# A change to a kernel

A Trainium2 kernel in raw Bass. Each change is traced through the code before it is run; then its result is given, and at the end why.

## The inputs

From the reference program:

~~~python
kernel_name = 'mk_metaformer_d2_conv_nhwc1024_r4_06e03b'
~~~

The reference program's inputs, by name, type and shape:

~~~text
x: float32 [16, 16, 16, 256]
L0_conv_t: float32 [16]
L0_conv_weights1: float32 [16, 16, 16, 2]
L0_conv_ke_weights: float32 [4, 8, 32]
L0_conv_ke_bias: float32 [1, 1, 32]
L0_ffn_router_w: float32 [8, 256]
L0_ffn_gate_w: float32 [8, 512, 256]
L0_ffn_up_w: float32 [8, 512, 256]
L0_ffn_down_w: float32 [8, 256, 512]
L1_conv_entry_w: float32 [3, 3, 256, 128]
L1_conv_entry_s: float32 [128]
L1_conv_entry_b: float32 [128]
L1_conv_vqk_w: float32 [128, 16]
L1_conv_vqk_s: float32 [16]
L1_conv_vqk_b: float32 [16]
L1_conv_hqk_w: float32 [128, 16]
L1_conv_hqk_s: float32 [16]
L1_conv_hqk_b: float32 [16]
L1_conv_val_w: float32 [128, 128]
L1_conv_val_s: float32 [128]
L1_conv_val_b: float32 [128]
L1_conv_vca_w0: float32 [128, 32]
L1_conv_vca_wh: float32 [4, 32, 32]
L1_conv_vca_we: float32 [32, 128]
L1_conv_hca_w0: float32 [128, 32]
L1_conv_hca_wh: float32 [4, 32, 32]
L1_conv_hca_we: float32 [32, 128]
L1_conv_end_w: float32 [128, 128]
L1_conv_end_s: float32 [128]
L1_conv_end_b: float32 [128]
L1_conv_il_w: float32 [256, 128]
L1_conv_il_s: float32 [128]
L1_conv_il_b: float32 [128]
L1_ffn_w_router: float32 [8, 256]
L1_ffn_w1_stack: float32 [8, 256, 256]
L1_ffn_w2_stack: float32 [8, 256, 256]
L1_ffn_ws1: float32 [512, 256]
L1_ffn_ws2: float32 [256, 512]
~~~

## The kernel

This version passes the check below. Parts that the changes do not touch are left out, as marked.

~~~python
from contextlib import ExitStack
import numpy as np
import concourse.bass as bass
from concourse import mybir
ALU = mybir.AluOpType
ACT = mybir.ActivationFunctionType
AX_X = mybir.AxisListType.X
F32 = mybir.dt.float32
I32 = mybir.dt.int32
HALF = mybir.dt.float32r
P = 128
IMAGES, ROWS, COLS, C = 16, 16, 16, 256
TOKENS = IMAGES * ROWS * COLS
TILES = TOKENS // P
KC = C // P
HALVES = TILES // IMAGES
ROWS_T = ROWS // HALVES
MODES = 16
E = 8
# ... lines 20 to 23 left out
SLOT_TILES = (2 * TOKENS // P + E - 1 + 3) // 4 * 4
ROUND_T = 4
AHEAD = 2
CHUNKS, CHUNK_T = 4, 8
RING = 2
# ... lines 29 to 31 left out
def constants():
    parts = {}
# ... lines 34 to 37 left out
    parts["dft"] = dft.reshape(KC, P, 2 * MODES).transpose(1, 0, 2).reshape(P, -1)
    twice = np.where(m == 0, 1.0, 2.0)
    idft = np.concatenate([twice * np.cos(angle), -twice * np.sin(angle) * (m > 0)], 1).T / C
    parts["idft"] = np.tile(idft, (4, 1))
# ... lines 42 to 48 stand in the diff
    parts["ones"] = np.ones((P, P))
    j = np.arange(2 * MODES)
    freq = np.exp(-np.log(10000.0).astype(np.float32) * (j % MODES).astype(np.float32) / np.float32(MODES))
    parts["freq"] = np.pad(freq[:, None], ((0, P - 2 * MODES), (0, 0)))
    parts["phase"] = np.pad(np.where(j >= MODES, np.pi / 2, 0.0)[:, None], ((0, P - 2 * MODES), (0, 0)))
# ... lines 54 to 62 left out
    for name, a in parts.items():
        a = np.asarray(a, np.float32)
        kind = "konst_mix" if name in ("dft", "idft", "freq", "phase", "head", "row_of") else "konst_attn" if name[:5] == "same_" else "konst"
# ... lines 66 to 69 left out
class Chain:
    def __init__(self, eng, sem):
        self.eng, self.sem, self.n = eng, sem, 0
    def __call__(self, ins):
        ins.then_inc(self.sem, 1)
        self.n = self.n + 1
        self.eng.wait_ge(self.sem, self.n)
def build(nc, A, out, upto=4):
    _, where = constants()
    ctx = ExitStack()
    with ctx:
        live = []
        def sem(name):
            live.append(nc.alloc_semaphore(name=name))
            return live[-1]
# ... lines 85 to 88 left out
        def sb(name, shape, dt=F32, on=ctx):
            return on.enter_context(nc.sbuf_tensor(name, shape, dt))
        def pb(name, width, on=ctx):
            return on.enter_context(nc.psum_tensor(name, [P, width], F32))
        konst = {}
        def place_tables(kind, on=ctx):
            konst[kind] = sb(f"{kind}_sb", [P, sum(w for k, _, w in where.values() if k == kind)], on=on)
        place_tables("konst")
        def K(name, parts=P):
            kind, at, w = where[name]
# ... lines 99 to 105 stand in the diff
        rstds = sb("rstds", [P, TILES])
        twice_mean = sb("twice_mean", [P, CHUNK_T])
        var_eps = sb("var_eps", [P, CHUNK_T])
        sqrt_v = sb("sqrt_v", [P, CHUNK_T])
        rstd = sb("rstd", [P, CHUNK_T])
# ... lines 111 to 118 stand in the diff
        up0 = sb("up0", [P, E * KC * I0], on=moe0)
        loads = {n: nc.alloc_semaphore(name=f"loaded_{n}") for n in ("konst", "x_first", "x", "spectral", "router0", "w0", "router1", "conv", "attn")}
        def x_tile(j, width=C, n=1):
            return x_res[:, bass.ds(j * C, n * C)]
# ... lines 123 to 130 left out
        def split_weights(tag, stage, parts):
            step = stage[0].shape[1]
            s_in = [sem(f"{tag}_stage_in{b}") for b in range(RING)]
            s_high, s_low = sem(f"{tag}_high"), sem(f"{tag}_low")
            pieces = [(src, high, low, slice(at, at + step)) for src, high, low in parts for at in range(0, high.shape[1], step)]
            def split(pool):
                def load(n):
                    src, _, _, cols = pieces[n]
                    pool.dma_start(stage[n % RING][:, :], src[:, cols]).then_inc(s_in[n % RING], 16)
                for n in range(RING):
                    load(n)
                for n, (_, high, low, cols) in enumerate(pieces):
                    pool.wait_ge(s_in[n % RING], (n // RING + 1) * 16)
# ... lines 144 to 150 left out
        def layer_norm(dve, chain, s, eps, add=None, between=None, after=None):
# ... lines 152 to 215 left out
        def copy_transposes(act, s, xT, bankT, used):
            def copies(c):
                for i in range(CHUNK_T // HALVES):
# ... lines 219 to 221 left out
                    nc.scalar.activation(xT[i % RING][:, :], bankT[i % RING][:, :], ACT.Copy).then_inc(s["copied"], 1)
# ... lines 223 to 234 left out
        def router(tag, w_router, load, split=None):
            on = ExitStack()
            with on:
                s = {n: sem(f"{tag}_{n}") for n in ("var", "sqrt", "xn", "transposed", "copied", "logits", "chain", "shifted",
                                                    "exp", "totals", "bases", "begun", "filled")}
                s_one_hot, s_spread, s_equal = ([sem(f"{tag}_{n}{k}") for k in range(2)] for n in ("one_hot", "spread", "equal"))
                s["stored"] = [sem(f"{tag}_stored{b}") for b in range(RING)]
                xT = [sb(f"{tag}_xT{b}", [P, KC * HALVES * P], on=on) for b in range(RING)]
# ... lines 243 to 253 stand in the diff
                ends = sb(f"{tag}_ends", [P, E], on=on)
                offset = sb(f"{tag}_offset", [P, E], on=on)
                pos = sb(f"{tag}_pos", [P, 2 * TILES], on=on)
# ... lines 257 to 262 stand in the diff
                BATCH = 4
                at_row = [[sb(f"{tag}_at_row{k}{b}", [P, BATCH * P], HALF, on=on) for b in range(RING)] for k in range(2)]
                at_tile = [[sb(f"{tag}_at_tile{k}{b}", [P, BATCH * SLOT_TILES], HALF, on=on) for b in range(RING)] for k in range(2)]
                block = on.enter_context(nc.Block())
                @block.sync
                def _(sp):
                    rows = h_dram.rearrange("(j p) c -> p j c", p=P)
                    for b in range(RING):
                        sp.sem_inc(s["stored"][b], 16)
                    with sp.Fori(0, IMAGES // RING) as q:
                        for b in range(RING):
                            n = q * RING + b
                            sp.wait_ge(s["xn"], n + 1)
                            sp.dma_start(rows[:, bass.ds(n * HALVES, HALVES), :],
                                         xn[b][:, :].rearrange("p (h c) -> p h c", c=C)).then_inc(s["stored"][b], 16)
                    for b in range(RING):
                        sp.wait_ge(s["stored"][b], IMAGES // RING * 16 + 16)
# ... lines 280 to 284 left out
                def _(pool):
                    if split is not None:
                        split(pool)
                    with pool.Fori(0, TILES // BATCH // RING) as q:
                        for b in range(RING):
                            n = q * RING + b
                            for k in range(2):
                                pool.wait_ge(s_equal[k], n + 1)
                                pool.sem_inc(s["begun"], 1)
                                nc.gpsimd.tensor_tensor(table(at_tile[k][b]), table(at_tile[k][b]).bitcast(F32), tokens(token, n * BATCH, SLOT_TILES),
                                                        ALU.mult).then_inc(s_one_hot[k], 1)
                @block.scalar
                def _(act):
                    act.sem_inc(s["copied"], RING)
                    layer_norm_sqrt(act, s, 0)
                    copy_transposes(act, s, xT, bankT, "logits")
                    act.wait_ge(s["shifted"], 1)
                    nc.scalar.activation(work[:, :], prob[:, :], ACT.Exp).then_inc(s["exp"], 1)
                @block.tensor
                def _(pe):
                    pe.sem_inc(s["transposed"], RING)
                    pe.sem_inc(s["logits"], RING)
                    for k in range(2):
                        pe.sem_inc(s_spread[k], RING)
                    pe.wait_ge(loads[load], 16)
# ... lines 310 to 323 left out
                    nc.tensor.matmul(sums_ps[:, 0:E], K("before"), totals, start=True, stop=True)
                    nc.tensor.matmul(sums_ps[:, E:2 * E], K("ones"), totals, start=True, stop=True).then_inc(s["bases"], 1)
                    nc.tensor.matmul(ids_ps[:, :], K("ident"), zeros[:, :], start=True, stop=False)
                    with pe.Fori(0, TILES // BATCH // RING) as q:
                        for b in range(RING):
# ... lines 329 to 335 stand in the diff
                @block.vector
                def _(dve):
                    chain = Chain(dve, s["chain"])
                    nc.vector.memset(etile[:, :], 0.0)
# ... lines 340 to 380 left out
                    chain(nc.vector.tensor_scalar(offset[:, :], offset[:, :], float(P), -1.0, ALU.mult, ALU.add))
                    chain(nc.vector.tensor_tensor(offset[:, :], offset[:, :], sums_ps[:, 0:E], ALU.add))
                    chain(nc.vector.tensor_tensor(by_token(chosen), count[:, :].rearrange("p (e j) -> p j e", e=E),
                                                  over_j(offset[:, :]), ALU.add))
# ... lines 385 to 391 stand in the diff
                    chain(nc.vector.scalar_tensor_tensor(out=slot_row[:, :], in0=slot_tile[:, :], scalar=-float(P), in1=pos[:, :],
                                                         op0=ALU.mult, op1=ALU.add))
                    half = SLOT_TILES // 2
                    pe3 = past.rearrange("p (s e) -> p s e", e=E)
                    for h in range(2):
                        tiles = slice(h * half, (h + 1) * half)
                        chain(nc.vector.tensor_tensor(pe3, K("ramp", 1)[:, tiles].unsqueeze(2).broadcast_to([1, half, E]),
                                                      ends[0:1, :].unsqueeze(1).broadcast_to([1, half, E]), ALU.is_ge))
                        chain(nc.vector.reduce_sum(etile[:, tiles], pe3, AX_X))
                    chain(nc.vector.tensor_scalar(etile[:, 0:SLOT_TILES], etile[:, 0:SLOT_TILES], float(E - 1), None, ALU.min))
                    for i in range(1, ROUND_T + AHEAD):
                        ith = etile[:, i:i + SLOT_TILES].rearrange("p (q f) -> p q f", f=ROUND_T)[:, :, 0]
# ... lines 404 to 410 stand in the diff
                            for k in range(2):
                                at = n * BATCH + k * TILES
                                dve.wait_ge(s_spread[k], n + 1)
                                nc.vector.tensor_tensor(table(at_row[k][b]), K("ramp").unsqueeze(1).broadcast_to([P, BATCH, P]),
                                                        tokens(slot_row, at, P), ALU.is_equal)
# ... lines 416 to 422 stand in the diff
            on = ExitStack()
            with on:
# ... lines 425 to 442 stand in the diff
                bankU = [pb(f"{tag}_bankU{b}", 512, on=on) for b in range(RING)] if gate is not None else bankG
                bankY = [pb(f"{tag}_bankY{b}", 512, on=on) for b in range(RING)]
                block = on.enter_context(nc.Block())
                rounds = (n_tiles - 2 * AHEAD) // DEPTH
                def steps(eng, step, prepare=lambda q: None):
                    with eng.Fori(0, rounds) as q:
                        prepare(q)
                        for i in range(AHEAD, DEPTH + AHEAD):
                            step(q * DEPTH + i, i)
                    prepare(rounds)
                    for t in range(rounds * DEPTH + AHEAD, n_tiles):
                        step(t, t - rounds * DEPTH, ahead=t + AHEAD < n_tiles)
# ... lines 455 to 474 stand in the diff
                        def store(t):
                            sp.wait_ge(s["sum"], t * 2 + 2)
# ... lines 477 to 503 stand in the diff
                    pe.sem_inc(s["a_turned"], RING)
                    pe.sem_inc(s["down"], RING)
                    for name, value in load:
                        pe.wait_ge(loads[name], value)
                    def turn_h(t, i):
                        pe.wait_ge(s_rows[i % DEPTH], (t - i) * (16 // DEPTH) + (i // DEPTH + 1) * 16)
# ... lines 510 to 512 left out
                        last.then_inc(s["h_turned"], 1)
                    def turn_a(t, i):
                        pe.wait_ge(s["a"], t + 1 + RING)
                        pe.wait_ge(s["a_copied"], t + 1)
# ... lines 517 to 537 left out
                    def project_back(t, i):
                        e = expert[i]
                        pe.wait_ge(s["a_copied"], t + 2)
                        pe.wait_ge(s["y_copied"], t + 1)
# ... lines 542 to 544 left out
                        last.then_inc(s["down"], 1)
# ... lines 546 to 565 left out
                def _(act):
                    act.sem_inc(s["h_copied"], 1)
                    act.sem_inc(s["y_copied"], RING)
                    def copy_h(t, i):
                        act.wait_ge(s["h_turned"], t + 1)
# ... lines 571 to 580 left out
                                             ACT.Silu if gate is not None else ACT.Relu).then_inc(s["act"], 1)
                    def copy_a(t, i):
                        act.wait_ge(s["a_turned"], t + 1 + RING)
                        act.wait_ge(s["down"], t + 1)
# ... lines 585 to 592 stand in the diff
                            copy_h(t + 2, i + 2)
                        if len(down) == 2 and i >= 1:
                            copy_a(t - 1, i - 1)
                        if experts and i >= 2:
# ... lines 597 to 608 left out
                def _(dve):
                    dve.sem_inc(s["a"], RING)
                    dve.sem_inc(s["a_copied"], 1)
                    def low_h(t, i):
                        if len(up) == 2:
                            dve.wait_ge(s["h_high"], t + 1)
                            low_half(nc.vector, hT[i % RING][1][:, :], bankH[:, 0:C], hT[i % RING][0][:, :]).then_inc(s["h_copied"], 1)
# ... lines 616 to 620 left out
                    def copy_a(t, i):
                        if len(down) == 2:
                            dve.wait_ge(s["a_high"], t + 1)
                            low_half(nc.vector, aT[i % RING][1][:, :], bankA[:, 0:hidden], aT[i % RING][0][:, :]).then_inc(s["a_copied"], 1)
                            return
                        dve.wait_ge(s["a_turned"], t + 1 + RING)
                        dve.wait_ge(s["down"], t + 1)
                        nc.vector.tensor_copy(aT[i % RING][0][:, :], bankA[:, 0:hidden]).then_inc(s["a_copied"], 1)
                    def add_y(t, i):
# ... lines 630 to 642 stand in the diff
                        multiply(t, i)
                        if ahead:
                            low_h(t + 2, i + 2)
                        if i >= 1:
# ... lines 647 to 654 left out
                    copy_a(n_tiles - 1, n_tiles - 1)
                    if not experts:
                        add_y(n_tiles - 2, n_tiles - 2)
                        add_y(n_tiles - 1, n_tiles - 1)
# ... lines 659 to 669 stand in the diff
            bankC = [pb(f"conv_bankC{b}", 512, on=on) for b in range(RING)]
            padded = [sb(f"conv_padded{n}", [P, KC * IMAGES * IMG], HALF, on=on) for n in range(2)]
            block = on.enter_context(nc.Block())
            def image(part, kc, n):
                return padded[part][:, bass.ds(kc * IMAGES * IMG + n * IMG, IMG)].rearrange("p (y z) -> p y z", z=W2)[:, 1:ROWS + 1, 1:COLS + 1]
            def turned(b, kc):
# ... lines 676 to 693 stand in the diff
                act.wait_ge(loads["conv"], 16)
                nc.scalar.activation(w_half[0][:, :], w_raw[:, :], ACT.Copy).then_inc(s["w_high"], 1)
                act.wait_ge(loads["attn"], ATTN_LOADS * 16)
                act.wait_ge(s["border"], 1)
# ... lines 698 to 702 left out
                def relu(g, b):
                    act.wait_ge(s["conv"], g + 1)
# ... lines 705 to 723 left out
            def _(dve):
                chain = Chain(dve, s["chain"])
                dve.sem_inc(s["copied"], RING)
# ... lines 727 to 733 left out
                last.then_inc(s["border"], 1)
                def weights():
                    dve.wait_ge(s["w_high"], 1)
                    low_half(nc.vector, w_half[1][:, :], w_raw[:, :], w_half[0][:, :]).then_inc(s["w_low"], 1)
# ... lines 738 to 748 stand in the diff
                        dve.sem_inc(s["complete"], 1)
                sums = pooled[:, :].rearrange("p (k n) -> p k n", k=KC)
                def lows(n, b):
                    dve.wait_ge(s["high"], n + 1)
                    for kc in range(KC):
                        low_half(nc.vector, image(1, kc, n), turned(b, kc), image(0, kc, n))
                    nc.vector.reduce_sum(sums[:, :, bass.ds(n, 1)], bankT[b][:, :].rearrange("p (k t) -> p k t", k=KC), AX_X).then_inc(s["copied"], 1)
# ... lines 756 to 759 left out
            def _(pe):
                pe.sem_inc(s["transposed"], RING)
                def turn(n, b):
                    transpose_image(pe, s, n, b, bankT[b])
                def convolve(g, b):
# ... lines 765 to 772 left out
                    last.then_inc(s["conv"], 1)
# ... lines 774 to 786 left out
        def axial_scores(split):
            on = ExitStack()
            with on:
                STEPS = IMAGES // 2
                names = ("mask", "projected", "queries", "values_t", "values", "chain", "att")
                s = {n: sem(f"axial_{n}") for n in names}
                for ax in ("down", "along"):
                    for n in ("scores", "max", "exp", "soft", "turned", "turned_sb"):
                        s[n, ax] = sem(f"axial_{n}_{ax}")
                s["att_sb"], s["begun"] = sem("axial_att_sb"), sem("axial_begun")
# ... lines 797 to 799 left out
                q = {ax: [sb(f"axial_q_{ax}{b}", [G, 512], on=on) for b in range(RING)] for ax in ("down", "along")}
                val_t = [sb(f"axial_val_t{b}", [F, 512], on=on) for b in range(RING)]
                val = [sb(f"axial_val{b}", [P, 512], on=on) for b in range(RING)]
                expo = {ax: [sb(f"axial_exp_{ax}{b}", [P, 512], on=on) for b in range(RING)] for ax in ("down", "along")}
                nmax = {ax: sb(f"axial_nmax_{ax}", [P, 4], on=on) for ax in ("down", "along")}
                total = {ax: sb(f"axial_total_{ax}", [P, 4], on=on) for ax in ("down", "along")}
# ... lines 806 to 808 left out
                block = on.enter_context(nc.Block())
# ... lines 810 to 818 left out
                def _(pool):
                    split(pool)
                @block.tensor
                def _(pe):
                    pe.sem_inc(s["values_t"], RING)
                    pe.wait_ge(s["mask"], 1)
                    pe.wait_ge(loads["attn"], ATTN_LOADS * 16)
# ... lines 826 to 844 left out
                    def attend(g, b):
# ... lines 846 to 851 left out
                        pe.wait_ge(s["turned_sb", "down"], g + 1)
# ... lines 853 to 868 left out
                def _(act):
# ... lines 870 to 891 left out
                    act.wait_ge(loads["attn"], ATTN_LOADS * 16)
# ... lines 893 to 895 left out
                def _(dve):
                    chain = Chain(dve, s["chain"])
                    dve.wait_ge(loads["attn"], ATTN_LOADS * 16)
# ... lines 899 to 902 left out
                    def copies(g, b):
                        dve.wait_ge(s["turned", "down"], g + 1)
                        nc.vector.tensor_copy(att_down[:, :], bankP["down"][:, :]).then_inc(s["turned_sb", "down"], 1)
                        dve.wait_ge(s["turned", "along"], g + 1)
                        nc.vector.tensor_copy(att_along[:, bass.ds(g * 512, 512)], bankP["along"][:, :]).then_inc(s["turned_sb", "along"], 1)
# ... lines 908 to 912 left out
                    def sum_rows(g):
                        dve.wait_ge(s["att_sb"], g + 1)
                        dve.sem_inc(s["begun"], 1)
# ... lines 916 to 961 left out
        def axial_along():
            on = ExitStack()
            with on:
                s = {n: sem(f"rows_{n}") for n in ("sums", "layer", "leaky", "gate", "chain", "gated", "turned", "turned_sb", "att", "att_sb", "begun")}
# ... lines 966 to 974 left out
                block = on.enter_context(nc.Block())
                @block.tensor
                def _(pe):
                    pe.sem_inc(s["turned"], RING)
                    pe.sem_inc(s["att"], RING)
                    g_tensor(pe)
                    def turn(g, b):
                        pe.wait_ge(s["gated"], g + 1)
                        pe.wait_ge(s["turned_sb"], g + 1)
                        for t in range(4):
                            last = nc.tensor.transpose(bankX[b][:, t * P:(t + 1) * P], gated[b][:, t * P:(t + 1) * P], K("ident"))
                        last.then_inc(s["turned"], 1)
                    def attend(g, b):
                        pe.wait_ge(s["turned_sb"], g + 1 + RING)
                        pe.wait_ge(s["att_sb"], g + 1)
                        for t in range(4):
                            last = nc.tensor.matmul(bankO[b][:, t * P:(t + 1) * P], val[b][:, t * P:(t + 1) * P],
                                                    att_along[:, bass.ds((g * 4 + t) * P, P)], start=True, stop=True)
                        last.then_inc(s["att"], 1)
                    with pe.Fori(0, IMAGES // 4) as r:
                        for b in range(2):
                            turn(r * 2 + b, b)
                        for b in range(2):
                            attend(r * 2 + b, b)
                @block.scalar
                def _(act):
                    act.sem_inc(s["turned_sb"], RING)
                    act.sem_inc(s["att_sb"], RING)
                    g_scalar(act)
                    with act.Fori(0, IMAGES // 4) as r:
                        for b in range(2):
                            g = r * 2 + b
                            act.wait_ge(s["turned"], g + 1 + RING)
                            act.wait_ge(s["att"], g + 1)
                            nc.scalar.activation(val[b][:, :], bankX[b][:, :], ACT.Copy).then_inc(s["turned_sb"], 1)
                        for b in range(2):
                            g = r * 2 + b
                            act.wait_ge(s["att"], g + 1 + RING)
                            nc.scalar.activation(feat[:, bass.ds(g * 512, 512)], bankO[b][:, :], ACT.Copy).then_inc(s["att_sb"], 1)
                @block.vector
                def _(dve):
# ... lines 1016 to 1025 left out
                    def sum_columns(g):
                        dve.wait_ge(s["att_sb"], g + 1 + RING)
                        dve.sem_inc(s["begun"], 1)
# ... lines 1029 to 1039 left out
        def attention_output():
            on = ExitStack()
            with on:
                s = {n: sem(f"cols_{n}") for n in ("sums", "layer", "leaky", "gate", "chain", "gated", "out", "added", "weights", "branch", "branch_sb")}
# ... lines 1044 to 1054 left out
                block = on.enter_context(nc.Block())
                @block.tensor
                def _(pe):
                    pe.sem_inc(s["out"], RING)
# ... lines 1059 to 1080 left out
                def _(act):
                    act.wait_ge(s["branch"], 1)
                    nc.scalar.activation(branch[:, :], bankI[0:IMAGES, 0:F], ACT.Relu).then_inc(s["branch_sb"], 1)
                    g_scalar(act)
                @block.vector
                def _(dve):
                    chain = Chain(dve, s["chain"])
                    dve.sem_inc(s["added"], RING)
# ... lines 1089 to 1095 left out
                    def apply_gate(g, b):
# ... lines 1097 to 1101 left out
                        nc.vector.tensor_copy(picked[b][:, :].rearrange("p (n z) -> p n z", n=2),
                                              K("ident", IMAGES)[:, bass.ds(g * 2, 2)].unsqueeze(2).broadcast_to([IMAGES, 2, P])).then_inc(s["gated"], 1)
# ... lines 1104 to 1121 left out
        with ExitStack() as on:
            s = {n: sem(f"mix_{n}") for n in ("var", "sqrt", "xn", "transposed", "copied", "dft", "chain", "chain_act",
# ... lines 1124 to 1153 left out
            block = on.enter_context(nc.Block())
            @block.sync
            def _(sp):
                x_rows = A["x"].rearrange("(j p) c -> p j c", p=P)
                def load_x(c):
                    dst = x_res[:, c * CHUNK_T * C:(c + 1) * CHUNK_T * C].rearrange("p (j c) -> p j c", c=C)
                    return sp.dma_start(dst, x_rows[:, c * CHUNK_T:(c + 1) * CHUNK_T, :])
                load_x(0).then_inc(loads["x_first"], 16)
                for kind in ("konst", "konst_mix"):
                    sp.dma_start(konst[kind][:, :], A[kind]).then_inc(loads["konst"], 16)
                sp.wait_ge(loads["spectral"], (3 + ROWS_T) * 16)
                for c in range(1, CHUNKS):
                    load_x(c).then_inc(loads["x"], 16)
                sp.dma_start(router0[:, :], A["L0_ffn_router_w"]).then_inc(loads["router0"], 16)
                sp.wait_ge(loads["x"], (CHUNKS - 1) * 16)
                for dst, name in ((gate0, "gate"), (up0, "up")):
                    sp.dma_start(dst[:, :], A[f"L0_ffn_{name}_w"], max_dma_last_dim=32768).then_inc(loads["w0"], 16)
            @block.scalar
            def _(act):
                act.dma_start(t_b[:, :], A["L0_conv_t"].unsqueeze(0).broadcast_to([2 * MODES, ROWS])).then_inc(loads["spectral"], 16)
                act.dma_start(ke[:, :], A["L0_conv_ke_weights"]).then_inc(loads["spectral"], 16)
                act.dma_start(bias_b[:, :], A["L0_conv_ke_bias"].broadcast_to([P, 2 * MODES])).then_inc(loads["spectral"], 16)
                for r in range(ROWS_T):
                    act.dma_start(w_rep[r * COLS:(r + 1) * COLS, :], A["L0_conv_weights1"]).then_inc(loads["spectral"], 16)
                layer_norm_sqrt(act, s, 0)
                act.wait_ge(s["arg"], 1)
                nc.scalar.activation(emb[:, :], arg[:, :], ACT.Sin).then_inc(s["sin"], 1)
                act.wait_ge(s["magnitude2"], 2)
                nc.scalar.activation(theta_abs[:, :], theta_sq[:, :], ACT.Sqrt).then_inc(s["magnitude"], 1)
                nc.scalar.activation(w_abs[:, :], w_sq[:, :], ACT.Sqrt).then_inc(s["magnitude"], 1)
                act.sem_inc(s["copied"], RING)
                copy_transposes(act, s, xT, bankT, "dft")
                for g in range(2):
                    act.wait_ge(s["turned"], g + 1)
                    nc.scalar.activation(turned[0][:, g * 512:(g + 1) * 512], bankT[g][:, :], ACT.Copy).then_inc(s["turned_high"], 1)
            @block.gpsimd
            def _(pool):
                pool.wait_ge(loads["konst"], 2 * 16)
                pool.wait_ge(loads["spectral"], (3 + ROWS_T) * 16)
                shape = [P, MODES, ROWS_T, COLS]
                w4 = w_rep[:, :].rearrange("p (o m r) -> p m o r", m=MODES, r=2)
                rows = K("row_of").unsqueeze(1).unsqueeze(3)
                for r in range(2):
                    for m in range(MODES):
                        last = nc.gpsimd.tensor_tensor(
                            bd[r][:, m * P:(m + 1) * P].rearrange("p (t o) -> p t o", o=COLS),
                            w4[:, m, :, r].unsqueeze(1).broadcast_to([P, ROWS_T, COLS]),
                            K("row_of").unsqueeze(2).broadcast_to([P, ROWS_T, COLS]), ALU.mult)
                    last.then_inc(s["block_diag"], 1)
                pool.wait_ge(s["magnitude"], 2)
                wa = w_abs[:, :].rearrange("p (o m) -> p m o", m=MODES)
                for m in range(MODES):
                    last = nc.gpsimd.tensor_tensor(
                        bd[2][:, m * P:(m + 1) * P].rearrange("p (t o) -> p t o", o=COLS),
                        wa[:, m, :].unsqueeze(1).broadcast_to([P, ROWS_T, COLS]),
                        K("row_of").unsqueeze(2).broadcast_to([P, ROWS_T, COLS]), ALU.mult)
                last.then_inc(s["block_diag"], 1)
            @block.vector
            def _(dve):
                chain = Chain(dve, s["chain"])
                th = theta[:, :].rearrange("p (h r m) -> p h r m", h=HALVES, r=2)
                def time_weights():
                    dve.wait_ge(loads["konst"], 2 * 16)
# ... lines 1217 to 1406 left out
                def _(sp):
                    stored = sem("out_stored")
                    sp.dma_start(out.rearrange("(j p) c -> p j c", p=P), x_res[:, :].rearrange("p (j c) -> p j c", c=C)).then_inc(stored, 16)
                    sp.wait_ge(stored, 16)
# ... lines 1411 to 1459 left out
~~~

## The check

Each version is built for the chip and then run in the instruction-level simulator with its race detector on. The run must end, and the outputs must be finite and agree with the reference within bounds. A version can fail by a data race, a semaphore race, a deadlock, NaN or inf, wrong values, a read of memory that it has not written, or a refusal by the build. The simulator fills memory that was never written with NaN and refuses most reads of bytes that still belong to an earlier tile. The race detector takes semaphore waits and drains, with what follows from them, as order. Queue order serves between TensorE's matmuls and transposes, except in the row-tile case below; on another engine it does not order a compute instruction's write after an earlier compute instruction's read, whatever the distance. It also counts as data races, when nothing orders them, two engines on one PSUM bank and 32-partition quadrant, reads included; two matmuls from different row tiles of one tiling mode into one bank and quadrant; and two Pool instructions in which different Q7 cores both read or both write the same 16 partitions, the cores being counted from each operand's start partition. A wait on an engine's compute instruction covers its earlier compute instructions. Most reads of SBUF or PSUM bytes last written under another tensor's name are refused, padding included.

## Change 1, to the kernel above

~~~diff
--- before.py
+++ after.py
@@ -42,7 +42,6 @@
     parts["ident"] = np.eye(P)
     parts["ramp"] = np.tile(np.arange(P)[None, :], (P, 1))
     parts["column"] = np.arange(P)[:, None]
-    parts["tile_base"] = np.tile(P * np.arange(TILES)[None, :], (P, 1))
     parts["first_wins"] = np.tile(E - np.arange(E)[None, :], (P, 1))
     parts["row_of"] = (np.arange(P)[:, None] // COLS == np.arange(ROWS_T)[None, :])
     parts["before"] = (np.arange(P)[:, None] < np.arange(P)[None, :])
@@ -99,7 +98,8 @@
             return konst[kind][0:parts, at:at + w]
         x_res = sb("x_res", [P, TILES * C])
         h_dram = nc.dram_tensor("h_rows", (TOKENS, C), F32, kind="Internal").ap()
-        y_dram = nc.dram_tensor("y_rows", (SLOT_TILES * P, C), F32, kind="Internal").ap()
+        y_dram = nc.dram_tensor("y_rows", (2 * TOKENS + SLOT_TILES * P, C), F32, kind="Internal").ap()
+        y_pairs = y_dram[0:2 * TOKENS, :].rearrange("(j p k) c -> p j k c", p=P, k=2)
         router0 = sb("router0_sb", [P, KC * E])
         stats = sb("stats", [P, CHUNK_T * 6])
         means = sb("means", [P, TILES])
@@ -111,8 +111,8 @@
         newton = sb("newton", [P, CHUNK_T])
         xn = [sb(f"xn{b}", [P, HALVES * C]) for b in range(RING)]
         w_top = sb("w_top", [P, 2 * TILES])
-        pos_i = sb("pos_i", [P, 2 * TILES], I32)
         ids_i = sb("ids_i", [P, SLOT_TILES], I32)
+        slots_i = sb("slots_i", [P, SLOT_TILES], I32)
         experts_i = sb("experts_i", [1, SLOT_TILES // ROUND_T], I32)
         moe0 = ExitStack()
         gate0 = sb("gate0", [P, E * KC * I0], on=moe0)
@@ -243,11 +243,11 @@
                 bankT = [pb(f"{tag}_bankT{b}", 512, on=on) for b in range(RING)]
                 logits_ps = pb(f"{tag}_logits", TILES * E, on=on)
                 sums_ps = pb(f"{tag}_sums", 2 * E, on=on)
-                ids_ps = pb(f"{tag}_ids", SLOT_TILES, on=on)
+                ids_ps = pb(f"{tag}_ids", 2 * SLOT_TILES, on=on)
                 prob, work, *one_hot = [x[:, h * TILES * E:(h + 1) * TILES * E] for x in xT for h in range(2)]
                 chosen = xn[0][:, 0:TILES * E]
                 count = xn[0][:, TILES * E:2 * TILES * E]
-                zeros = sb(f"{tag}_zeros", [P, SLOT_TILES], on=on)
+                zeros = sb(f"{tag}_zeros", [P, 2 * SLOT_TILES], on=on)
                 top = [sb(f"{tag}_top{k}", [P, TILES], on=on) for k in range(2)]
                 row = sb(f"{tag}_row", [P, TILES], on=on)
                 tiles_of = sb(f"{tag}_tiles_of", [P, E], on=on)
@@ -257,6 +257,7 @@
                 slot_tile = sb(f"{tag}_slot_tile", [P, 2 * TILES], on=on)
                 slot_row = sb(f"{tag}_slot_row", [P, 2 * TILES], on=on)
                 token = sb(f"{tag}_token", [P, TILES], on=on)
+                twice, second, spare, unused = (sb(f"{tag}_{n}", [P, SLOT_TILES], on=on) for n in ("twice", "second", "spare", "unused"))
                 past = xn[1][0:1, 0:SLOT_TILES // 2 * E]
                 etile = sb(f"{tag}_etile", [1, SLOT_TILES + ROUND_T + AHEAD], on=on)
                 packed = sb(f"{tag}_packed", [1, SLOT_TILES // ROUND_T], on=on)
@@ -329,7 +330,7 @@
                             for k in range(2):
                                 pe.wait_ge(s_one_hot[k], q * RING + b + 1)
                                 for i in range(BATCH):
-                                    last = nc.tensor.matmul(ids_ps[:, :], at_row[k][b][:, i * P:(i + 1) * P],
+                                    last = nc.tensor.matmul(ids_ps[:, k * SLOT_TILES:(k + 1) * SLOT_TILES], at_row[k][b][:, i * P:(i + 1) * P],
                                                             at_tile[k][b][:, i * SLOT_TILES:(i + 1) * SLOT_TILES], start=False, stop=False)
                                 last.then_inc(s_spread[k], 1)
                     nc.tensor.matmul(ids_ps[:, :], K("ident"), zeros[:, :], start=False, stop=True).then_inc(s["filled"], 1)
@@ -385,7 +386,6 @@
                     for k in range(2):
                         chain(nc.vector.tensor_tensor(work[:, :], one_hot[k][:, :], chosen[:, :], ALU.mult))
                         chain(nc.vector.reduce_sum(pos[:, k * TILES:(k + 1) * TILES], by_token(work), AX_X))
-                    nc.vector.tensor_copy(pos_i[:, :], pos[:, :])
                     chain(nc.vector.tensor_scalar(slot_tile[:, :], pos[:, :], 1.0 / P, -0.5 + 0.5 / P, ALU.mult, ALU.add))
                     chain(nc.vector.tensor_scalar(slot_tile[:, :], slot_tile[:, :], ROUND, None, ALU.add))
                     chain(nc.vector.tensor_scalar(slot_tile[:, :], slot_tile[:, :], -ROUND, None, ALU.add))
@@ -404,7 +404,10 @@
                         before = etile[:, 0:SLOT_TILES].rearrange("p (q f) -> p q f", f=ROUND_T)[:, :, 0] if i == 1 else packed[:, :]
                         to = experts_i if i == ROUND_T + AHEAD - 1 else packed
                         chain(nc.vector.scalar_tensor_tensor(out=to[:, :], in0=ith, scalar=float(E ** i), in1=before, op0=ALU.mult, op1=ALU.add))
-                    chain(nc.vector.tensor_scalar(token[:, :], K("tile_base"), K("column"), None, ALU.add))
+                    nc.vector.tensor_scalar(unused[:, :], K("ramp")[:, 0:SLOT_TILES], float(P), K("column"), ALU.mult, ALU.add)
+                    chain(nc.vector.tensor_scalar(token[:, :], K("ramp")[:, 0:TILES], float(P), K("column"), ALU.mult, ALU.add))
+                    nc.vector.tensor_scalar(unused[:, :], unused[:, :], 2.0 * TOKENS + 2.0, None, ALU.add)
+                    chain(nc.vector.tensor_scalar(token[:, :], token[:, :], 1.0, None, ALU.add))
                     with dve.Fori(0, TILES // BATCH // RING) as q:
                         for b in range(RING):
                             n = q * RING + b
@@ -416,7 +419,15 @@
                                 nc.vector.tensor_tensor(table(at_tile[k][b]), K("ramp")[:, 0:SLOT_TILES].unsqueeze(1).broadcast_to([P, BATCH, SLOT_TILES]),
                                                         tokens(slot_tile, at, SLOT_TILES), ALU.is_equal).then_inc(s_equal[k], 1)
                     dve.wait_ge(s["filled"], 1)
-                    chain(nc.vector.tensor_copy(ids_i[:, :], ids_ps[:, :]))
+                    of = [ids_ps[:, k * SLOT_TILES:(k + 1) * SLOT_TILES] for k in range(2)]
+                    chain(nc.vector.tensor_scalar(twice[:, :], of[0], 2.0, None, ALU.mult))
+                    chain(nc.vector.scalar_tensor_tensor(out=twice[:, :], in0=of[1], scalar=2.0, in1=twice[:, :], op0=ALU.mult, op1=ALU.add))
+                    chain(nc.vector.tensor_scalar(spare[:, :], twice[:, :], 0.5, 1.0, ALU.mult, ALU.max))
+                    nc.vector.tensor_scalar(ids_i[:, :], spare[:, :], -1.0, None, ALU.add)
+                    chain(nc.vector.tensor_scalar(second[:, :], of[1], 0.0, -2.0, ALU.is_gt, ALU.add))
+                    chain(nc.vector.scalar_tensor_tensor(out=spare[:, :], in0=twice[:, :], scalar=0.0, in1=unused[:, :], op0=ALU.is_equal, op1=ALU.mult))
+                    chain(nc.vector.tensor_tensor(twice[:, :], twice[:, :], second[:, :], ALU.add))
+                    chain(nc.vector.tensor_tensor(slots_i[:, :], twice[:, :], spare[:, :], ALU.add))
         def mlp(tag, n_tiles, hidden, up, down, gate=None, load=(), experts=True, sink=None):
             KI = hidden // P
             DEPTH = ROUND_T
@@ -425,18 +436,17 @@
                 s = {n: sem(f"{tag}_{n}") for n in ("h_turned", "h_high", "h_copied", "gated", "up", "act", "a", "a_turned", "a_high",
                                                     "a_copied", "down", "y_copied", "sum")}
                 s_rows = [sem(f"{tag}_rows{g}") for g in range(DEPTH)]
-                s_stored = [sem(f"{tag}_stored{b}") for b in range(RING)]
-                s_routed = [sem(f"{tag}_routed{g}") for g in range(2 * DEPTH)]
+                s_stored = [sem(f"{tag}_stored{g}") for g in range(DEPTH)]
+                s_routed = [sem(f"{tag}_routed{g}") for g in range(DEPTH)]
                 def operand(name, width, w):
                     dt = F32 if len(w) == 1 else HALF
                     return [[sb(f"{tag}_{name}{b}_{part}", [P, width], dt, on=on) for part in range(len(w))] for b in range(RING)]
                 rows = [sb(f"{tag}_rows_sb{g}", [P, C], on=on) for g in range(DEPTH)]
-                DEPTH_R = 2 * DEPTH
-                routed = [sb(f"{tag}_routed_sb{g}", [P, C], on=on) for g in range(DEPTH_R)] if not experts else None
+                routed = [sb(f"{tag}_routed_sb{g}", [P, 2 * C], on=on) for g in range(DEPTH)] if not experts else None
                 hT = operand("hT", C, up)
                 a_sb = [sb(f"{tag}_a_sb{b}", [P, hidden], on=on) for b in range(RING)]
                 aT = operand("aT", hidden, down)
-                y_sb = [sb(f"{tag}_y_sb{b}", [P, C], on=on) for b in range(RING)] if experts else None
+                y_sb = [sb(f"{tag}_y_sb{g}", [P, C], on=on) for g in range(DEPTH)] if experts else None
                 bankH = pb(f"{tag}_bankH", 512, on=on)
                 bankA = pb(f"{tag}_bankA", 512, on=on)
                 bankG = [pb(f"{tag}_bankG{b}", 512, on=on) for b in range(RING)]
@@ -455,20 +465,22 @@
                 @block.gpsimd
                 def _(pool):
                     if experts:
+                        LATE = 2 * DEPTH
+                        def scatter(t):
+                            pool.wait_ge(s["y_copied"], t + 1 + RING)
+                            nc.gpsimd.indirect_dma_start(y_dram, bass.IndirectOffsetOnAxis(ap=slots_i[:, t:t + 1], axis=0),
+                                                         y_sb[t % DEPTH][:, :], None).then_inc(s_stored[t % DEPTH], 16)
                         for t in range(n_tiles):
                             if t >= DEPTH:
                                 pool.wait_ge(s["h_turned"], t - DEPTH + 1)
                             nc.gpsimd.indirect_dma_start(rows[t % DEPTH][:, :], None, h_dram,
                                                          bass.IndirectOffsetOnAxis(ap=ids_i[:, t:t + 1], axis=0)).then_inc(s_rows[t % DEPTH], 16)
-                    else:
-                        for j in range(n_tiles):
-                            for k in range(2):
-                                u = j * 2 + k
-                                if u >= DEPTH_R:
-                                    pool.wait_ge(s["sum"], u - DEPTH_R + 1)
-                                nc.gpsimd.indirect_dma_start(
-                                    routed[u % DEPTH_R][:, :], None, y_dram,
-                                    bass.IndirectOffsetOnAxis(ap=pos_i[:, j + k * TILES:j + k * TILES + 1], axis=0)).then_inc(s_routed[u % DEPTH_R], 16)
+                            if t >= LATE:
+                                scatter(t - LATE)
+                        for t in range(n_tiles - LATE, n_tiles):
+                            scatter(t)
+                        for g in range(DEPTH):
+                            pool.wait_ge(s_stored[g], n_tiles // DEPTH * 16)
                 @block.sync
                 def _(sp):
                     if not experts:
@@ -477,27 +489,21 @@
                             sp.dma_start(sink[bass.ds(t * P, P), :], x_tile(t)).then_inc(s_stored[0], 16)
                         def load(t, g):
                             sp.dma_start(rows[g][:, :], h_dram[bass.ds(t * P, P), :]).then_inc(s_rows[g], 16)
-                        for t in range(2 * DEPTH):
-                            if t >= DEPTH:
-                                sp.wait_ge(s["h_turned"], t - DEPTH + 1)
-                            load(t, t % DEPTH)
-                        with sp.Fori(2, n_tiles // DEPTH) as q:
+                        def load_routed(t, g):
+                            sp.dma_start(routed[g][:, :].rearrange("p (j k c) -> p j k c", j=1, k=2),
+                                         y_pairs[:, bass.ds(t, 1), :, :]).then_inc(s_routed[g], 16)
+                        for t in range(DEPTH):
+                            load(t, t)
+                            load_routed(t, t)
+                        with sp.Fori(1, n_tiles // DEPTH) as q:
                             for g in range(DEPTH):
                                 sp.wait_ge(s["h_turned"], (q - 1) * DEPTH + g + 1)
                                 load(q * DEPTH + g, g)
-                                store((q - 2) * DEPTH + g)
-                        for t in range(n_tiles - 2 * DEPTH, n_tiles):
+                                store((q - 1) * DEPTH + g)
+                                load_routed(q * DEPTH + g, g)
+                        for t in range(n_tiles - DEPTH, n_tiles):
                             store(t)
                         sp.wait_ge(s_stored[0], n_tiles * 16)
-                    else:
-                        for b in range(RING):
-                            sp.sem_inc(s_stored[b], 16)
-                        with sp.Fori(0, n_tiles // RING) as q:
-                            for b in range(RING):
-                                sp.wait_ge(s["y_copied"], q * RING + b + 1 + RING)
-                                sp.dma_start(y_dram[bass.ds((q * RING + b) * P, P), :], y_sb[b][:, :]).then_inc(s_stored[b], 16)
-                        for b in range(RING):
-                            sp.wait_ge(s_stored[b], n_tiles // RING * 16 + 16)
                 @block.tensor
                 def _(pe):
                     pe.sem_inc(s["up"], RING)
@@ -585,8 +591,11 @@
                         nc.scalar.activation(aT[i % RING][0][:, :], bankA[:, 0:hidden], ACT.Copy).then_inc(s["a_high"], 1)
                     def copy_y(t, i):
                         act.wait_ge(s["down"], t + 1 + RING)
-                        act.wait_ge(s_stored[i % RING], (t - i) * (16 // RING) + i // RING * 16 + 16)
-                        nc.scalar.activation(y_sb[i % RING][:, :], bankY[i % RING][:, 0:C], ACT.Copy).then_inc(s["y_copied"], 1)
+                        if i >= DEPTH:
+                            act.wait_ge(s_stored[i % DEPTH], (t - i) * (16 // DEPTH) + i // DEPTH * 16)
+                        elif not isinstance(t, int):
+                            act.wait_ge(s_stored[i % DEPTH], (t - i) * (16 // DEPTH))
+                        nc.scalar.activation(y_sb[i % DEPTH][:, :], bankY[i % RING][:, 0:C], ACT.Copy).then_inc(s["y_copied"], 1)
                     def step(t, i, ahead=True):
                         activate(t, i)
                         if ahead:
@@ -630,13 +639,12 @@
                         dve.wait_ge(s["down"], t + 1 + RING)
                         nc.vector.tensor_tensor(x_tile(t), x_tile(t), bankY[i % RING][:, 0:C], ALU.add).then_inc(s["y_copied"], 1)
                         for k in range(2):
-                            u = i * 2 + k
-                            dve.wait_ge(s_routed[u % DEPTH_R], (t - i) * (2 * 16 // DEPTH_R) + (u // DEPTH_R + 1) * 16)
                             if k == 0:
+                                dve.wait_ge(s_routed[i % DEPTH], (t - i) * (16 // DEPTH) + (i // DEPTH + 1) * 16)
                                 dve.wait_ge(s["y_copied"], t + 1 + RING)
                             else:
                                 dve.wait_ge(s["sum"], t * 2 + 1)
-                            nc.vector.scalar_tensor_tensor(out=x_tile(t), in0=routed[u % DEPTH_R][:, :],
+                            nc.vector.scalar_tensor_tensor(out=x_tile(t), in0=routed[i % DEPTH][:, k * C:(k + 1) * C],
                                                                  scalar=w_top[:, bass.ds(t + k * TILES, 1)], in1=x_tile(t),
                                                                  op0=ALU.mult, op1=ALU.add).then_inc(s["sum"], 1)
                     def step(t, i, ahead=True):
@@ -659,11 +667,11 @@
         def entry_convolution(on):
             W2 = COLS + 2
             IMG = (ROWS + 2) * W2
-            DEPTH = 16
+            DEPTH = 4
             s = {n: sem(f"conv_{n}") for n in ("var", "sqrt", "xn", "transposed", "high", "copied", "border", "chain", "conv", "feat",
                                                "w_high", "w_low", "sum", "complete")}
             s_in = [sem(f"conv_in{g}") for g in range(DEPTH)]
-            y_in = [sb(f"conv_y{g}", [P, C], on=on) for g in range(DEPTH)]
+            y_in = [sb(f"conv_y{g}", [P, HALVES * 2 * C], on=on) for g in range(DEPTH)]
             w_raw = sb("conv_w_raw", [P, 9 * KC * F], on=on)
             w_half = [sb(f"conv_w_half{n}", [P, 9 * KC * F], HALF, on=on) for n in range(2)]
             bankT = [pb(f"conv_bankT{b}", 512, on=on) for b in range(RING)]
@@ -676,18 +684,17 @@
                 return bankT[b][:, kc * 256:(kc + 1) * 256].rearrange("p (y z) -> p y z", z=COLS)
             @block.sync
             def _(sp):
-                sp.dma_start(w_raw[:, :], A["conv_w"]).then_inc(loads["conv"], 16)
+                def load_routed(n):
+                    sp.dma_start(y_in[n % DEPTH][:, :].rearrange("p (j k c) -> p j k c", j=HALVES, k=2),
+                                 y_pairs[:, n * HALVES:(n + 1) * HALVES, :, :]).then_inc(s_in[n % DEPTH], 16)
+                for n in range(DEPTH):
+                    load_routed(n)
+                    if n == 0:
+                        sp.dma_start(w_raw[:, :], A["conv_w"]).then_inc(loads["conv"], 16)
                 load_attention(sp)
-            @block.gpsimd
-            def _(pool):
-                for j in range(TILES):
-                    for k in range(2):
-                        u = j * 2 + k
-                        if u >= DEPTH:
-                            pool.wait_ge(s["sum"], u - DEPTH + 1)
-                        nc.gpsimd.indirect_dma_start(
-                            y_in[u % DEPTH][:, :], None, y_dram,
-                            bass.IndirectOffsetOnAxis(ap=pos_i[:, j + k * TILES:j + k * TILES + 1], axis=0)).then_inc(s_in[u % DEPTH], 16)
+                for n in range(DEPTH, IMAGES):
+                    sp.wait_ge(s["sum"], (n - DEPTH + 1) * 2 * HALVES)
+                    load_routed(n)
             @block.scalar
             def _(act):
                 act.sem_inc(s["feat"], 1)
@@ -738,11 +745,12 @@
                 def add_routed(c, tiles, complete=0):
                     for t in tiles:
                         for k in range(2):
-                            j, u = c * CHUNK_T + t, t * 2 + k
-                            dve.wait_ge(s_in[u % DEPTH], c * (CHUNK_T * 2 // DEPTH * 16) + (u // DEPTH + 1) * 16)
+                            j, u, n = c * CHUNK_T + t, t * 2 + k, t // HALVES
+                            if u % (2 * HALVES) == 0:
+                                dve.wait_ge(s_in[n % DEPTH], c * (CHUNK_T // HALVES // DEPTH * 16) + (n // DEPTH + 1) * 16)
                             if k == 1:
                                 dve.wait_ge(s["sum"], c * (CHUNK_T * 2) + u)
-                            nc.vector.scalar_tensor_tensor(out=x_tile(j), in0=y_in[u % DEPTH][:, :], scalar=w_top[:, bass.ds(j + k * TILES, 1)],
+                            nc.vector.scalar_tensor_tensor(out=x_tile(j), in0=y_in[n % DEPTH][:, u % (2 * HALVES) * C:(u % (2 * HALVES) + 1) * C], scalar=w_top[:, bass.ds(j + k * TILES, 1)],
                                                            in1=x_tile(j), op0=ALU.mult, op1=ALU.add).then_inc(s["sum"], 1)
                     if complete:
                         dve.wait_ge(s["sum"], c * (CHUNK_T * 2) + complete * 2)
~~~

### Trace

1. Hunks in order.
 - `tile_base` table dropped.
 - `y_dram` grows to 2*TOKENS + SLOT_TILES*P rows; `y_pairs` view added.
 - `pos_i` replaced by `slots_i`.
 - `ids_ps` and `zeros` doubled in width; new `twice, second, spare, unused`.
 - The spreading matmul writes a column half per k.
 - `pos_i` copy dropped; `token` now built from `ramp`; `unused` built.
 - `ids_i` and `slots_i` derived after `filled`.
 - mlp: `s_stored` has DEPTH entries, `s_routed` DEPTH, `routed` [P, 2C] x4, `y_sb` x4.
 - Pool: scatter of y added, gather of routed rows removed.
 - SP: plain routed loads added, y stores removed.
 - ACT: `copy_y` waits rewritten.
 - DVE: `add_y` waits and slices rewritten.
 - Conv: DEPTH 4, `y_in` of 4 tiles of 4 KiB, SP loads, Pool block gone, `add_routed` reindexed.

2. Numbers: TOKENS = 4096, TILES = 32, SLOT_TILES = 74 // 4 * 4 = 72, HALVES = 2, DEPTH = 4. `y_dram` has 8192 + 9216 = 17408 rows. `ids_ps` is 144 fp32 = 576 bytes, inside one 2 KiB bank. The opening identity matmul with `start=True` covers all 144 columns, and later ones use `start=False` into the same bank, so both halves accumulate in one group. The memset of `zeros` is in left-out lines.

3. Are the slot values right? `token` = 128j + p + 1, at most 4096, a power of two, so it needs no more mantissa bits than the old 4095. A used slot of choice 0 gives `twice` = 2(tok+1), `second` = -2, `spare` = 0, hence 2tok. Choice 1 gives `second` = 1 - 2 = -1, hence 2tok+1. An empty slot gives 0 - 2 + (128t + p + 8194) = 8192 + 128t + p, at most 17407. `y_pairs` addresses row (128j + p)*2 + k, the same rule. All scattered rows are distinct and in bounds. `ids_i` = max(tok+1, 1) - 1 is in 0..4095.

4. Unchained Vector writes: `unused` is written, then a chained `token` op follows. The chain wait covers the earlier write, so the second `unused` op reads it safely. `ids_i` reads `spare` without a chain, and the chained `second` op precedes the rewrite of `spare`, so that write-after-read is ordered. The second `unused` op is covered by the next chained `token` op. Each op has at most one PSUM tensor input, as the Trainium skill's PSUM page requires.

5. Pool in the expert mlp: for t = 0..71, gather t, and from t = 8 `scatter(t - LATE)`. Scatter 0 waits `y_copied >= 3`, which with the initial 2 means tile 0 copied. Its source `y_sb[0]` is then complete. Scatters 64..71 come in the trailing loop. The final wait is 72 // 4 * 16 = 288 on each semaphore, 18 scatters each. Gather t needs only tile t-4 turned. Scatter t-8 comes after gather t, so the compute has eight tiles ahead and no cycle appears.

6. Does `copy_y` wait for the scatter that last read its slot? Waits: for `i >= DEPTH`, `(t - i) * 4 + i // DEPTH * 16`; otherwise only when `not isinstance(t, int)`, `(t - i) * 4`. `steps` has rounds = (72 - 4) // 4 = 17, and runs `step(q * DEPTH + i, i)` for i = 2..5. The ACT step guards its last part with `if experts and i >= 2:`; the call under it is left out. The guard and the sibling `copy_a(t - 1, i - 1)` under `i >= 1` point to `copy_y` with t-2, i-2. Loop trips then copy tiles 4q + 0..3 with a symbolic t and wait 16q. At q = 0 that is zero; at q = 8 it is 128, eight prior scatters of the slot; at q = 16 it is 256, sixteen. These are right.

7. The tail: `for t in range(rounds * DEPTH + AHEAD, n_tiles)` gives t = 70, 71 as Python ints, with i = t - 68 = 2, 3. The copies are tiles 68 and 69 with i = 0 and 1. `i >= DEPTH` is false, and `not isinstance(68, int)` is false. No wait on `s_stored` is emitted. The omission fits a prologue where t == i, but here t - i = 68. The old line emitted its wait unconditionally.

8. Is tile 68 ordered by something else? Tile 68 writes `y_sb[0]`, whose last reader is scatter 64. The last ACT wait on `s_stored[0]` was 256 at tile 64, which proves scatter 60 only; the needed value is 272. The other wait in `copy_y`, `down >= 71`, comes from PE, which depends on `s_rows` of gathers. All gathers were issued before scatter 64, which is in the trailing Pool loop. `y_copied` runs from ACT to Pool, not back. The Pool wait for 288 comes after. Nothing observes completion of scatter 64 before ACT overwrites its source. The Trainium skill's DMA page leaves only the completion semaphore as the author's ordering. Tile 69 against scatter 65 in `y_sb[1]` is the same. Closing copies of 70 and 71, if called with i = t like `add_y(n_tiles - 2, n_tiles - 2)`, wait 17*16 = 272 and are right.

9. Non-expert mlp: SP loads routed 0..3. In trip q it stores tile 4(q-1)+g after `sum >= 2t+2`, so both halves of `routed[g]` have been consumed before `load_routed(4q+g)`. The DVE wait at k = 0 is 16 times the slot's load count. k = 1 reads the other half of the same landed load. Closed.

10. Conv: image n lands in slot n % 4. For n = 4, `sum >= 4` means tiles 0 and 1 are finished. The DVE wait is 16c + 16 with t // 2 in 0..3, the (c+1)th load of that slot. The slice u % 4 * C selects (j, k). `y_in` stays 16 KiB in total. Closed. `y_sb` grows by 2 KiB and router scratch by about 1.4 KiB; the full total cannot be formed.

11. The slot arithmetic, chained ops and SP loads hold. The `y_sb` reuse at tiles 68 and 69 lacks any ordering edge on every schedule, though its reach rests on the left-out `copy_y` call whose guard is visible. The forecast is a data race between the scatter DMA's read of `y_sb[0]` and the ACT write.

Verdict before the run: it fails with a data race (chance of passing: 12 in 100).

### Result

The version failed with a data race.

~~~text
RaceCondition: Single-core race (core 0)
WRITE(experts0_y_sb0) without proper synchronization with prior op READ(experts0_y_sb0) that updates experts0_stored0 to 272, but this WRITE only waited on experts0_stored0 >= 256. The prior op is SDMA packets on SWDGE queue 0 (qPoolDynamic) engines 0,1,2,3,4,5,6,7,8,9,10,11,12,13,14,15 (#144 on engine 0).
Prior Instruction I-2258 :  PL DMACopy out=[dt.float32@y_rows_set:[[256, 17408], [1, 256]]] in=[dt.float32@experts0_y_sb0_set:[[256, 128], [1, 256]], dt.int32@slots_i_set+64:[[72, 128], [1, 1]], R[Pool_last_index_2256]] queue=qPoolDynamic mode=Copy oob_is_err=True cce_op=AluOpType.bypass single_packet=False ant_dge_precooked=False  update:S[experts0_stored0]+=16
Current Instruction I-3224 : ACT Activation wait:S[experts0_down]>=71 out=[dt.float32@experts0_y_sb0_set:[[256, 128], [1, 256]]] in=[dt.float32@experts0_bankY0_set:[[512, 128], [1, 256]], 0, 1, 0] func=ActivationFunctionType.Copy  update:S[experts0_y_copied]++1
~~~

## Trying a fix

Steps 7 and 8 of the trace found this fault: I-3224, waiting `experts0_down` >= 71, is the copy of tile 68. It rewrites `experts0_y_sb0` with only `experts0_stored0` >= 256 observed, while the read by I-2258, scatter 64, completes at 272.

~~~diff
--- before.py
+++ after.py
@@ -594,5 +594,5 @@
                         if i >= DEPTH:
                             act.wait_ge(s_stored[i % DEPTH], (t - i) * (16 // DEPTH) + i // DEPTH * 16)
-                        elif not isinstance(t, int):
+                        elif not isinstance(t, int) or t > i:
                             act.wait_ge(s_stored[i % DEPTH], (t - i) * (16 // DEPTH))
                         nc.scalar.activation(y_sb[i % DEPTH][:, :], bankY[i % RING][:, 0:C], ACT.Copy).then_inc(s["y_copied"], 1)
~~~

Tiles 68 and 69 now wait for 68 * 4 = 272, which scatters 64 and 65 supply. Those scatters need only `y_copied` >= 67 and 68, and the last gather needs tile 67 turned, so no cycle appears. A symbolic `t` short-circuits the new comparison. The counts in the dense `mlp` and the convolution recount correctly. The remaining risk is a fault hidden behind the first one, since the run stopped in `experts0`. Chance of passing: 87 in 100.

The patched version passed the check.

The run passed, with the patched version not run on a chip. It confirms that waiting for 272 cures the reuse at tiles 68 and 69. Loop copies keep their old waits, so no order beyond the needed one is added and nothing of the change is given up. The printed lines show no other place to mend. That `copy_y` runs two tiles late rests partly on left-out calls; `experts0_down` >= 71 settles it for tile 68.

## Why change 1 failed

The deciding rule, with the message showing the missing count and the Trainium skill's DMA page naming the completion semaphore as the author's ordering: before an engine overwrites the source of a DMA, it must be ordered after the DMA's read of it, by its own wait on a completion count or by what follows from waits and drains. Before the change, `copy_y` waited on `s_stored[i % RING]` for every form of `t`. With t = 68 and i = 0 that wait was 544 + 16 = 560, the initial 16 plus 34 stores from that slot. A chip could send overwritten rows of tile 64 to `y_dram`, depending on timing; this was not run there.

The trace in hindsight. The forecast was right, and steps 7 and 8 decided it.

Step 5 is false in "the compute has eight tiles ahead". The gathers run eight ahead of the scatters, but `y_sb` has four slots, so the copy of tile 4 needs scatter 0 finished. Gather 8, ahead of it on Pool, needs only `h_turned` >= 5.

Steps 6 to 8 inferred the left-out call of `copy_y` with t-2, i-2; the message bears that out for tile 68. Tile 69 against scatter 65 is not named by the message, but the same new branch covers it in the patched version. Step 2 left the `zeros` memset open, and step 10 the space total; the patched version keeps both as the change made them, and it passed.

To carry over. When a ring's reuse wait is made conditional on the index form, run it for the unrolled tail as well as the prologue. There t is a Python int while i has restarted near zero, so compare the last wait value with the count of the DMA that last read the slot.
